# A change to a kernel

A Trainium2 kernel in raw Bass. Each change is traced through the code before it is run; then its result is given, and at the end why.

## The inputs

The reference program's inputs, by name, type and shape:

~~~text
L0_attn_hidden_states: float32 [8, 512, 512]
L0_attn_Wq: float32 [512, 2048]
L0_attn_Wk: float32 [512, 512]
L0_attn_Wv: float32 [512, 512]
L0_attn_Wo: float32 [2048, 512]
L0_ffn_router_w: float32 [32, 512]
L0_ffn_e_bias: float32 [32]
L0_ffn_W_gate: float32 [32, 512, 256]
L0_ffn_W_up: float32 [32, 512, 256]
L0_ffn_W_down: float32 [32, 256, 512]
L0_ffn_shared_gate: float32 [512, 512]
L0_ffn_shared_up: float32 [512, 512]
L0_ffn_shared_down: float32 [512, 512]
~~~

## The kernel

This version passes the check below. Parts that the changes do not touch are left out, as marked.

~~~python
from contextlib import ExitStack
import concourse.bass as bass
import numpy as np
from concourse import mybir
P = 128
F32 = mybir.dt.float32
BF16 = mybir.dt.bfloat16
FP16 = mybir.dt.float16
I32 = mybir.dt.int32
U32 = mybir.dt.uint32
ALU = mybir.AluOpType
ACT = mybir.ActivationFunctionType
AX_X = mybir.AxisListType.X
DM = 512
DC = DM // P
HEADS = 16
KV = 4
G = HEADS // KV
DH = 128
HALF = DH // 2
SEQ = 512
NT = SEQ // P
SUB = 32
NSUB = P // SUB
EPS = 1e-5
GATE_NORM = 16.0
ROPE_THETA = 10000.0
HUGE = 3.0e38
NEG = -1.0e30
THREE = ((0, 0), (0, 1), (1, 0))
X_SCALE = 2.0 ** 10
W_SCALE = 2.0 ** 10
O_SCALE = 2.0 ** 8
def attention_phase(nc, x, w_q, w_k, w_v, w_o, consts, x2, acc, rows):
    B = x.shape[0]
    QK = (G + 1) * DH
    with ExitStack() as ctx:
        def sb(name, shape, dt=F32):
            return ctx.enter_context(nc.sbuf_tensor(name, shape, dt))
        def sem(name):
            return ctx.enter_context(nc.semaphore(name))
# ... lines 42 to 87 left out
        qkv_ps = ctx.enter_context(nc.psum_tensor("qkv_ps", [P, 2 * 512], F32))
        tr_ps = [ctx.enter_context(nc.psum_tensor(f"tr_ps{n}", [P, 512], F32)) for n in range(2)]
        score_ps = [ctx.enter_context(nc.psum_tensor(f"score_ps{n}", [P, 512], F32)) for n in range(2)]
        out_ps = ctx.enter_context(nc.psum_tensor("out_ps", [P, 512], F32))
        prob_ps = [out_ps, ctx.enter_context(nc.psum_tensor("prob_ps", [P, 512], F32))]
        loaded = sem("constants_loaded")
# ... lines 94 to 100 left out
        table_cleared = sem("table_cleared")
# ... lines 102 to 152 left out
        PROJECTION = (0, 1, 3, 2)
        ALL_LOADS = 16 * 5
# ... lines 155 to 158 left out
        STAGES = len(stage)
# ... lines 160 to 181 left out
        def _(sp):
            sp.dma_start(x_in[:], x[0].rearrange("(i p) d -> p i d", p=P)).then_inc(x_loaded, 16)
            sp.dma_start(rope[:], consts["rope"].rearrange("(i p) a d -> p i a d", p=P)).then_inc(loaded, 16)
            for to, name in ((ident, "ident"), (upto, "upto"), (beyond, "beyond"), (keep, "keep")):
                sp.dma_start(to[:], consts[name]).then_inc(loaded, 16)
            for n in range(DC):
                sp.dma_start(stage[n], w_q[n * P:(n + 1) * P, :]).then_inc(stage_loaded[n], 16)
            for n, w in ((DC, w_k), (DC + 1, w_v)):
                sp.dma_start(stage[n].rearrange("p (c n) -> p c n", c=DC), w.rearrange("(c p) n -> p c n", p=P)).then_inc(stage_loaded[n], 16)
            for n in range(DC):
                sp.wait_ge(w_low, min(n + 2, DC + 1))
                sp.dma_start(wo_stage[n].rearrange("p (h n) -> p h n", h=G),
                             w_o[n * G * DH:(n + 1) * G * DH, :].rearrange("(h p) n -> p h n", p=P)).then_inc(stage_loaded[n + 1], 16)
            sp.wait_ge(w_low, STAGES + DC)
            sp.dma_start(x_acc[:], x[0].rearrange("(i p) d -> p i d", p=P)).then_inc(acc_loaded, 16)
            T, cap = B * SEQ, capacity(B * SEQ)
            sp.dma_start(rows.rearrange("(e c) n -> e c n", c=cap),
                         consts["empty"].unsqueeze(0).to_broadcast([E_, cap, ROW])).then_inc(table_cleared, 16)
            sp.dma_start(acc[T:T + cap, :], consts["empty"][:, 0:DM]).then_inc(table_cleared, 16)
            def next_in(b):
                sp.wait_ge(xn_turned, NT * b)
                sp.dma_start(x_in[:], x[b].rearrange("(i p) d -> p i d", p=P)).then_inc(x_loaded, 16)
            def store(b):
                for n in range(2):
                    sp.wait_ge(x2_added[n], KV * (NT // 2) * (b + 1))
                sp.dma_start(x2[b].rearrange("(i p) d -> p i d", p=P), x_acc[:]).then_inc(x2_stored, 16)
            def next_acc(b):
                sp.wait_ge(x2_stored, 16 * b)
                sp.dma_start(x_acc[:], x[b].rearrange("(i p) d -> p i d", p=P)).then_inc(acc_loaded, 16)
            if B > 1:
                next_in(1)
            if B > 2:
                with sp.Fori(0, B - 2) as b:
                    next_in(b + 2)
                    store(b)
                    next_acc(b + 1)
            if B > 1:
                store(B - 2)
                next_acc(B - 1)
            store(B - 1)
            sp.wait_ge(x2_stored, 16 * B)
            sp.wait_ge(table_cleared, 32)
        @block.gpsimd
        def _(pool):
            pool.wait_ge(loaded, ALL_LOADS)
            def rope_sines(a, i):
                pool.wait_ge(qk_ready, a + 1)
# ... lines 229 to 823 left out
E_ = 32
GROUPS = 8
TOP_GROUPS = 3
K = 4
FF = 256
FC = FF // P
SH = 512
SC = SH // P
ROUTE_SCALE = 2.5
FAR = 1.0e6
PICKED = -1.0e30
H_SCALE = 2.0 ** 6
def capacity(tokens):
    return -(-5 * tokens // (4 * E_))
def slot_tiles(cap):
    n = -(-cap // P)
    assert cap % n == 0
    return n, cap // n
AT_TOKEN = DM
AT_WEIGHTS = DM + 1
AT_SLOTS = AT_WEIGHTS + K
ROW = DM + 16
SETS = 5
class Held:
    def __init__(self, nc, ctx, cap):
        n_ct, ct = slot_tiles(cap)
        def sb(name, shape, dt=F32):
            return ctx.enter_context(nc.sbuf_tensor("held_" + name, shape, dt))
        self.room = sb("expert_w", [P, SETS, 3, DC * FF])
        self.ident = sb("ident", [P, P])
        self.own = sb("own", [ct, n_ct, E_])
        self.up_loaded = [ctx.enter_context(nc.semaphore(f"expert_up_loaded{n}")) for n in range(SETS)]
        self.down_loaded = [ctx.enter_context(nc.semaphore(f"expert_down_loaded{n}")) for n in range(SETS)]
    def gate(self, n):
        return self.room[:, n, 0, :].rearrange("p (c i) -> p c i", c=DC)
    def up(self, n):
        return self.room[:, n, 1, :].rearrange("p (c i) -> p c i", c=DC)
    def down(self, n):
        return self.room[:, n, 2, :].rearrange("p (c d) -> p c d", c=FC)
    def tail_room(self, n):
        flat = self.room[:, SETS - 2:SETS, :, :].rearrange("p n m w -> p (n m w)")
        return flat[:, n * 4 * DM:(n + 1) * 4 * DM].rearrange("p (r d) -> p r d", d=DM)
def load_expert(eng, held, w_gate, w_up, w_down, e):
    n = e % SETS
    eng.dma_start(held.gate(n), w_gate[e].rearrange("(c p) i -> p c i", p=P)).then_inc(held.up_loaded[n], 16)
    eng.dma_start(held.up(n), w_up[e].rearrange("(c p) i -> p c i", p=P)).then_inc(held.up_loaded[n], 16)
    eng.dma_start(held.down(n), w_down[e].rearrange("(c p) d -> p c d", p=P)).then_inc(held.down_loaded[n], 16)
def routing_phase(nc, x2, router_w, e_bias, shared_gate, shared_up, shared_down, consts, acc_dram, rows_dram, held,
                  w_gate, w_up, w_down):
    B = x2.shape[0]
    T = B * SEQ
    cap = capacity(T)
    GE = E_ // GROUPS
    RING = 3
    PICK_STEPS = 19
    PLACE_STEPS = 9
    with ExitStack() as ctx:
        def sb(name, shape, dt=F32):
            return ctx.enter_context(nc.sbuf_tensor("r_" + name, shape, dt))
        def sem(name):
            return ctx.enter_context(nc.semaphore("r_" + name))
        ident = held.ident
        before = sb("before", [P, P])
        before_b = sb("before_b", [P, P], BF16)
        ones_b = sb("ones_b", [P, P], BF16)
# ... lines 889 to 891 left out
        first = sb("first", [P, E_])
        which = sb("which", [P, E_])
        lower = sb("lower", [P, GROUPS, GROUPS])
        token = sb("token", [P, T // P])
        raw = [held.tail_room(n) for n in range(3)]
        turned_w = [[sb(f"w_t{n}_{part}", [P, 4, DM], FP16) for part in ("high", "low")] for n in range(3)]
        sg, su, sd = turned_w
        xr = [sb(f"xr{n}", [P, NT, DM]) for n in range(RING)]
# ... lines 900 to 926 left out
        picked = sb("picked", [P, NT, E_])
# ... lines 928 to 931 left out
        over = sb("over", [P, NT, E_])
        slot = sb("slot", [P, NT, E_])
# ... lines 934 to 937 left out
        tr_ps = [ctx.enter_context(nc.psum_tensor(f"r_tr_ps{n}", [P, 512], F32)) for n in range(2)]
        gate_ps = [ctx.enter_context(nc.psum_tensor(f"r_gate_ps{n}", [P, 512], F32)) for n in range(2)]
        up_ps = [ctx.enter_context(nc.psum_tensor(f"r_up_ps{n}", [P, 512], F32)) for n in range(2)]
        down_ps = gate_ps
        lg_ps = ctx.enter_context(nc.psum_tensor("r_lg_ps", [P, NT, E_], F32))
        pos_ps = ctx.enter_context(nc.psum_tensor("r_pos_ps", [P, NT, E_], F32))
        loaded = sem("loaded")
        cast = sem("cast")
        rw_turned = sem("rw_turned")
# ... lines 947 to 950 left out
        w_ready = sem("w_ready")
# ... lines 952 to 960 left out
        base_stored = sem("base_stored")
# ... lines 962 to 973 left out
        places_done = sem("places_done")
        place_step = sem("place_step")
        slots_step = sem("slots_step")
        slots_ready = sem("slots_ready")
        rest_cleared = sem("rest_cleared")
        token_copied = sem("token_copied")
        scattered = sem("scattered")
        ALL_LOADS = 16 * 9
        ONE_SCATTER = 16 * NT * K
        block = ctx.enter_context(nc.Block())
        @block.sync
        def _(sp):
            def load_x(b):
                sp.dma_start(xr[b % RING][:], x2[b].rearrange("(i p) d -> p i d", p=P)).then_inc(x_loaded[b % RING], 16)
            load_x(0)
            for to, name in ((ident, "ident"), (before, "before")):
                sp.dma_start(to[:], consts[name]).then_inc(loaded, 16)
            for to, w in zip(raw, (shared_gate, shared_up, shared_down)):
                sp.dma_start(to, w.rearrange("(r p) n -> p r n", p=P)).then_inc(shared_loaded, 16)
            sp.dma_start(rw[:], router_w).then_inc(loaded, 16)
            sp.dma_start(bias[:], e_bias.partition_broadcast(P)).then_inc(loaded, 16)
            sp.dma_start(first[:], consts["first"].partition_broadcast(P)).then_inc(loaded, 16)
            sp.dma_start(which[:], consts["which"].partition_broadcast(P)).then_inc(loaded, 16)
            sp.dma_start(lower[:], consts["lower"].partition_broadcast(P)).then_inc(loaded, 16)
            sp.dma_start(token[:], consts["token"]).then_inc(loaded, 16)
            sp.dma_start(held.own[:], consts["own"]).then_inc(loaded, 16)
            for b in range(1, min(RING, B)):
                load_x(b)
            for b in range(B):
                if b == max(B - 3, 0):
                    sp.wait_ge(w_ready, 12)
                    for e in range(SETS):
                        load_expert(sp, held, w_gate, w_up, w_down, e)
                sp.wait_ge(summed, NT * (b + 1))
                sp.dma_start(acc_dram[b * SEQ:(b + 1) * SEQ, :].rearrange("(i p) d -> p i d", p=P), xr[b % RING][:]).then_inc(base_stored, 16)
                if b + RING < B:
                    sp.wait_ge(base_stored, 16 * (b + 1))
                    load_x(b + RING)
            sp.wait_ge(base_stored, 16 * B)
        @block.gpsimd
        def _(pool):
            pool.wait_ge(loaded, ALL_LOADS)
            def y_low(b):
                for i in range(NT):
                    t = slice(i * P, (i + 1) * P)
                    if b >= 2:
                        pool.wait_ge(up_done, SC * (b - 1))
                    pool.wait_ge(y_high_ready, NT * b + i + 1)
                    nc.gpsimd.tensor_tensor(y_part[b % 2][1][:, :, t], y_t[:, :, t], y_part[b % 2][0][:, :, t],
                                            ALU.subtract).then_inc(y_low_ready, 1)
            def h_low(b, f):
                if b:
                    pool.wait_ge(down_done, NT * b)
                pool.wait_ge(h_high_ready, SC * b + f + 1)
                nc.gpsimd.tensor_tensor(h_part[1][:, f, :], h[:, f, :], h_part[0][:, f, :], ALU.subtract).then_inc(h_low_ready, 1)
            def copy_tokens(b):
                if b >= RING:
                    pool.wait_ge(scattered, ONE_SCATTER * (b - RING + 1))
                nc.gpsimd.tensor_copy(yn[b % RING][:, :, AT_TOKEN:AT_TOKEN + 1],
                                      token[:, b * NT:(b + 1) * NT].unsqueeze(2)).then_inc(token_copied, 1)
            def scatter(b, some):
                pool.wait_ge(rest_cleared, RING)
                pool.wait_ge(token_copied, b + 1)
                pool.wait_ge(yn_ready, NT * (b + 1))
                pool.wait_ge(slots_ready, b + 1)
                for n in some:
                    i, k = n // K, n % K
                    pool.indirect_dma_start(rows_dram, bass.IndirectOffsetOnAxis(ap=sk_i[:, i, k:k + 1], axis=0),
                                            yn[b % RING][:, i, :], None, bounds_check=E_ * cap - 1,
                                            oob_is_err=False).then_inc(scattered, 16)
            for n in range(RING):
                nc.gpsimd.memset(yn[n][:, :, AT_SLOTS + K:ROW], 0.0).then_inc(rest_cleared, 1)
            y_low(0)
            for b in range(B):
                if b < B - 1:
                    y_low(b + 1)
                copy_tokens(b)
                h_low(b, 0)
                scatter(b, range(0, 3))
                h_low(b, 1)
                scatter(b, range(3, 9))
                h_low(b, 2)
                scatter(b, range(9, 10))
                h_low(b, 3)
                scatter(b, range(10, NT * K))
            pool.wait_ge(scattered, ONE_SCATTER * B)
# ... lines 1060 to 1143 left out
        def _(pe):
# ... lines 1145 to 1176 left out
            def places(b):
                pe.wait_ge(picks_ready, b + 1)
                if b:
                    pe.wait_ge(place_step, PLACE_STEPS * b)
                for i in range(NT):
                    nc.tensor.matmul(pos_ps[:, i, :], before_b[:], picked_b[:, i, :], start=True, stop=False)
                    for other in range(i):
                        nc.tensor.matmul(pos_ps[:, i, :], ones_b[:], picked_b[:, other, :], start=False, stop=False)
                    ins = nc.tensor.matmul(pos_ps[:, i, :], ones_b[:], seen_b[:], start=False, stop=True)
                ins.then_inc(places_done, 1)
            def gate_up(b, f):
                m = SC * b + f
                if f < 2:
                    if b:
                        pe.wait_ge(summed, NT * b - 1 + f)
                        pe.wait_ge(h_step, 2 * SC * b)
                else:
                    pe.wait_ge(h_step, 2 * (m - 1))
                pe.wait_ge(y_low_ready, NT * (b + 1))
                for w, ps, done in ((sg, gate_ps, gate_done), (su, up_ps, up_done)):
                    for d in range(DC):
                        for n, (y_, w_) in enumerate(THREE):
                            ins = nc.tensor.matmul(ps[f % 2][:], w[w_][:, d, f * P:(f + 1) * P], y_part[b % 2][y_][:, d, :],
                                                   start=(d == 0 and n == 0), stop=(d == DC - 1 and n == 2))
                    ins.then_inc(done, 1)
# ... lines 1202 to 1209 left out
            logits(0)
            pe.wait_ge(w_ready, 12)
            for b in range(B):
                gate_up(b, 0)
                if b + 1 < B:
                    turn(b + 1)
                if b:
# ... lines 1217 to 1236 left out
        def _(dve):
# ... lines 1238 to 1267 left out
            def step(ins):
                nonlocal steps
                steps += 1
                ins.then_inc(pick_step, 1)
                dve.wait_ge(pick_step, PICK_STEPS * now + steps)
            def tt(out, a, c, op):
                return nc.vector.tensor_tensor(out, a, c, op)
            def over_tiles(t):
                return t.unsqueeze(1).to_broadcast([P, NT, E_])
# ... lines 1277 to 1316 left out
            def count_picks(b):
                if b:
                    dve.wait_ge(places_done, b)
                step(nc.vector.tensor_reduce(picked[:], hot[:].rearrange("p i k e -> p i e k"), AX_X, ALU.add))
                nc.vector.tensor_copy(seen_b[:], seen[:])
                step(nc.vector.tensor_copy(picked_b[:], picked[:]))
                step(nc.vector.tensor_reduce(seen_now[:], picked[:].rearrange("p i e -> p e i"), AX_X, ALU.add))
                tt(seen[:], seen[:], seen_now[:], ALU.add).then_inc(picks_ready, 1)
            def placing(b):
                def step(ins, n):
                    ins.then_inc(place_step, 1)
                    dve.wait_ge(place_step, PLACE_STEPS * b + n)
                if b >= RING:
                    dve.wait_ge(scattered, ONE_SCATTER * (b - RING + 1))
                step(tt(prod[:], hot[:], score[:].unsqueeze(2).to_broadcast([P, NT, K, E_]), ALU.mult), 1)
                step(nc.vector.tensor_reduce(wk[:], prod[:], AX_X, ALU.add), 2)
                step(nc.vector.tensor_reduce(wsum[:], wk[:], AX_X, ALU.add), 3)
                step(nc.vector.tensor_scalar(wsum[:], wsum[:], 1e-20, None, ALU.add), 4)
                step(nc.vector.reciprocal(wsum[:], wsum[:]), 5)
                step(tt(wk[:], wk[:], wsum[:].unsqueeze(2).to_broadcast([P, NT, K]), ALU.mult), 6)
                nc.vector.tensor_scalar(yn[b % RING][:, :, AT_WEIGHTS:AT_WEIGHTS + K], wk[:], ROUTE_SCALE / (H_SCALE * W_SCALE),
                                        None, ALU.mult)
            def slots(b):
                def step(ins, n):
                    ins.then_inc(place_step, 1)
                    dve.wait_ge(place_step, PLACE_STEPS * b + n)
                dve.wait_ge(places_done, b + 1)
                if b:
                    dve.wait_ge(scattered, ONE_SCATTER * b)
                nc.vector.tensor_scalar(over[:], pos_ps[:], float(cap), FAR, ALU.is_ge, ALU.mult)
                step(tt(slot[:], pos_ps[:], over_tiles(first[:]), ALU.add), 7)
                step(tt(slot[:], slot[:], over[:], ALU.add), 8)
                step(tt(prod[:], hot[:], slot[:].unsqueeze(2).to_broadcast([P, NT, K, E_]), ALU.mult), 9)
                sk = yn[b % RING][:, :, AT_SLOTS:AT_SLOTS + K]
                nc.vector.tensor_reduce(sk, prod[:], AX_X, ALU.add).then_inc(slots_step, 1)
                dve.wait_ge(slots_step, b + 1)
                nc.vector.tensor_copy(sk_i[:], sk).then_inc(slots_ready, 1)
            def silu_product(b, f):
                m = SC * b + f
                dve.wait_ge(sig_ready, m + 1)
                nc.vector.tensor_tensor(sig[:, f % 2, :], sig[:, f % 2, :], gate_ps[f % 2][:], ALU.mult).then_inc(h_step, 1)
                dve.wait_ge(h_step, 2 * m + 1)
                dve.wait_ge(up_done, m + 1)
                if b:
                    dve.wait_ge(h_low_ready, SC * b)
                nc.vector.scalar_tensor_tensor(out=h[:, f, :], in0=sig[:, f % 2, :], scalar=O_SCALE / (X_SCALE * W_SCALE) ** 2,
                                               in1=up_ps[f % 2][:], op0=ALU.mult, op1=ALU.mult).then_inc(h_step, 1)
# ... lines 1364 to 1391 left out
            for b in range(B):
                if b:
                    placing(b)
                silu_product(b, 0)
                if b:
                    slots(b)
                else:
                    picks(0)
# ... lines 1400 to 1405 left out
                if not b:
                    placing(0)
                    slots(0)
                if b + 1 < B:
                    group_scores(b + 1)
                    best_groups(b + 1)
                silu_product(b, 2)
# ... lines 1413 to 1416 left out
                    count_picks(b + 1)
                for i in range(NT):
                    residual(b, i)
def expert_phase(nc, T, w, rows_dram, acc_dram, out, held):
    cap = capacity(T)
    n_ct, ct = slot_tiles(cap)
    XS = 4
    w_gate, w_up, w_down = w
    out_rows = out.rearrange("b t d -> (b t) d")
    with ExitStack() as ctx:
        def sb(name, shape, dt=F32):
            return ctx.enter_context(nc.sbuf_tensor("e_" + name, shape, dt))
        def sem(name):
            return ctx.enter_context(nc.semaphore("e_" + name))
        def sems(name, n):
            return [sem(f"{name}{i}") for i in range(n)]
        def banks(name):
            return [ctx.enter_context(nc.psum_tensor(f"e_{name}{n}", [P, 512], F32)) for n in range(2)]
        ident = held.ident
        mine = [sb(f"mine{n}", [ct, n_ct, K]) for n in range(XS)]
        share = [sb(f"share{n}", [ct, n_ct]) for n in range(XS)]
        goal = [sb(f"goal{n}", [ct, n_ct], I32) for n in range(XS)]
        xg = [sb(f"xg{n}", [ct, n_ct, ROW]) for n in range(XS)]
        yo = [sb(f"yo{n}", [ct, n_ct, DM]) for n in range(XS)]
        wg_part, wu_part, wd_part = ([[sb(f"{name}{n}_{part}", shape, FP16) for part in ("high", "low")] for n in range(2)]
# ... lines 1442 to 1455 left out
        mine_step = sem("mine_step")
        share_ready = sem("share_ready")
        added = sem("added")
        copied_out = sem("copied_out")
        turned = sem("turned")
        xp_ready = sem("xp_ready")
        gate_done = sem("gate_done")
# ... lines 1463 to 1465 left out
        down_done = sem("down_done")
        yo_ready = sem("yo_ready")
        ONE_ADD = 16 * n_ct
        def copy_half(eng, n):
            part = slice(n * T // 2, (n + 1) * T // 2)
            eng.dma_start(out_rows[part].rearrange("(p r) d -> p (r d)", p=P),
                          acc_dram[part].rearrange("(p r) d -> p (r d)", p=P)).then_inc(copied_out, 16)
        block = ctx.enter_context(nc.Block())
        @block.sync
        def _(sp):
            def load_x(e):
                if e >= XS:
                    sp.wait_ge(turned, n_ct * (e - XS + 1))
                    sp.wait_ge(share_ready, e - XS + 1)
                sp.dma_start(xg[e % XS][:], rows_dram[e * cap:(e + 1) * cap, :].rearrange("(j p) d -> p j d", p=ct)).then_inc(x_loaded[e % XS], 16)
            for e in range(XS):
                load_x(e)
            for e in range(XS, E_):
                if e >= SETS:
                    sp.wait_ge(w_low, 3 * (e - SETS + 1))
                    load_expert(sp, held, w_gate, w_up, w_down, e)
                load_x(e)
            sp.wait_ge(added, ONE_ADD * E_)
            copy_half(sp, 0)
            sp.wait_ge(copied_out, 32)
        @block.gpsimd
        def _(pool):
            def weigh(e):
                n = e % XS
                pool.wait_ge(x_loaded[n], 16 * (e // XS + 1))
                if e >= XS:
                    pool.wait_ge(yo_ready, n_ct * (e - XS + 1))
                    pool.wait_ge(added, ONE_ADD * (e - XS + 1))
                for j in range(n_ct):
                    ins = nc.gpsimd.tensor_scalar(mine[n][:, j, :], xg[n][:, j, AT_SLOTS:AT_SLOTS + K], held.own[:, j, e:e + 1], None,
                                                  ALU.is_equal)
                ins.then_inc(mine_step, 1)
                pool.wait_ge(mine_step, 3 * e + 1)
                nc.gpsimd.tensor_tensor(mine[n][:], mine[n][:], xg[n][:, :, AT_WEIGHTS:AT_WEIGHTS + K], ALU.mult).then_inc(mine_step, 1)
                pool.wait_ge(mine_step, 3 * e + 2)
                nc.gpsimd.tensor_tensor(mine[n][:, :, 0:2], mine[n][:, :, 0:2], mine[n][:, :, 2:4], ALU.add).then_inc(mine_step, 1)
                pool.wait_ge(mine_step, 3 * e + 3)
                nc.gpsimd.tensor_tensor(share[n][:].unsqueeze(2), mine[n][:, :, 0:1], mine[n][:, :, 1:2], ALU.add)
                nc.gpsimd.tensor_copy(goal[n][:].unsqueeze(2), xg[n][:, :, AT_TOKEN:AT_TOKEN + 1]).then_inc(share_ready, 1)
            def add(e):
                n = e % XS
                pool.wait_ge(share_ready, e + 1)
                if e:
                    pool.wait_ge(added, ONE_ADD * e)
                pool.wait_ge(yo_ready, n_ct * (e + 1))
                for j in range(n_ct):
                    pool.indirect_dma_start(acc_dram, bass.IndirectOffsetOnAxis(ap=goal[n][:, j:j + 1], axis=0), yo[n][:, j, :], None,
                                            bounds_check=T + cap - 1, oob_is_err=True, compute_op=ALU.add).then_inc(added, 16)
            for e in range(2):
                weigh(e)
            for e in range(E_):
                if e + 2 < E_:
                    weigh(e + 2)
                add(e)
            pool.wait_ge(added, ONE_ADD * E_)
        @block.scalar
        def _(act):
            act.preload_act_table_set("sigmoid_and_others")
            def up_high(e):
                act.wait_ge(held.up_loaded[e % SETS], 32 * (e // SETS + 1))
                if e >= 2:
                    act.wait_ge(up_done, e - 1)
                for whole, part in ((held.gate(e % SETS), wg_part), (held.up(e % SETS), wu_part)):
                    nc.scalar.activation(part[e % 2][0][:], whole, ACT.Copy, scale=W_SCALE).then_inc(w_high, 1)
            def down_high(e):
                act.wait_ge(held.down_loaded[e % SETS], 16 * (e // SETS + 1))
                if e >= 2:
                    act.wait_ge(down_done, n_ct * (e - 1))
                nc.scalar.activation(wd_part[e % 2][0][:], held.down(e % SETS), ACT.Copy, scale=W_SCALE).then_inc(w_high, 1)
            def copy_turned(e):
                for j in range(n_ct):
                    act.wait_ge(turned, n_ct * e + j + 1)
                    nc.scalar.activation(xp_t[e % 2][0][:, :, j * ct:(j + 1) * ct],
                                         tr_ps[j % 2][:, 0:DC * ct].rearrange("p (c t) -> p c t", c=DC),
                                         ACT.Copy, scale=X_SCALE).then_inc(x_high_ready, 1)
            def copy_down(e):
                act.wait_ge(share_ready, e + 1)
                if e >= XS:
                    act.wait_ge(added, ONE_ADD * (e - XS + 1))
                for j in range(n_ct):
                    act.wait_ge(down_done, n_ct * e + j + 1)
                    nc.scalar.activation(yo[e % XS][:, j, :], down_ps[j % 2][0:ct, :], ACT.Copy,
                                         scale=share[e % XS][:, j:j + 1]).then_inc(yo_ready, 1)
            up_high(0)
            copy_turned(0)
            for e in range(E_):
                down_high(e)
                if e + 1 < E_:
                    up_high(e + 1)
                    copy_turned(e + 1)
                act.wait_ge(gate_done, e + 1)
                if e >= 2:
                    act.wait_ge(h_step, 2 * (e - 1))
                nc.scalar.activation(sig[e % 2][:], by_chunk(gate_ps[e % 2]), ACT.Sigmoid,
                                     scale=1.0 / (X_SCALE * W_SCALE)).then_inc(sig_ready, 1)
                if e:
                    copy_down(e - 1)
                act.wait_ge(h_step, 2 * (e + 1))
                nc.scalar.copy(h_part[e % 2][0][:], h[e % 2][:]).then_inc(h_high_ready, 1)
            copy_down(E_ - 1)
            act.wait_ge(added, ONE_ADD * E_)
            copy_half(act, 1)
            act.wait_ge(copied_out, 32)
        @block.vector
        def _(dve):
            def low(part, whole, scale):
                return nc.vector.scalar_tensor_tensor(out=part[1], in0=whole, scalar=scale, in1=part[0], op0=ALU.mult,
                                                      op1=ALU.subtract)
            def up_low(e):
                if e >= 2:
                    dve.wait_ge(up_done, e - 1)
                for m, (whole, part) in enumerate(((held.gate(e % SETS), wg_part), (held.up(e % SETS), wu_part))):
                    dve.wait_ge(w_high, 3 * e + m + 1)
                    low([t[:] for t in part[e % 2]], whole, W_SCALE).then_inc(w_low, 1)
            def down_low(e):
                if e >= 2:
                    dve.wait_ge(down_done, n_ct * (e - 1))
                dve.wait_ge(w_high, 3 * e + 3)
                low([t[:] for t in wd_part[e % 2]], held.down(e % SETS), W_SCALE).then_inc(w_low, 1)
            def x_low(e):
                for j in range(n_ct):
                    dve.wait_ge(x_high_ready, n_ct * e + j + 1)
                    low([t[:, :, j * ct:(j + 1) * ct] for t in xp_t[e % 2]],
                        tr_ps[j % 2][:, 0:DC * ct].rearrange("p (c t) -> p c t", c=DC), X_SCALE).then_inc(xp_ready, 1)
            up_low(0)
            x_low(0)
            for e in range(E_):
                down_low(e)
                if e + 1 < E_:
                    up_low(e + 1)
                    x_low(e + 1)
                dve.wait_ge(sig_ready, e + 1)
                nc.vector.tensor_tensor(sig[e % 2][:], sig[e % 2][:], by_chunk(gate_ps[e % 2]), ALU.mult).then_inc(h_step, 1)
                dve.wait_ge(h_step, 2 * e + 1)
                dve.wait_ge(up_done, e + 1)
                nc.vector.scalar_tensor_tensor(out=h[e % 2][:], in0=sig[e % 2][:], scalar=H_SCALE / (X_SCALE * W_SCALE) ** 2,
                                               in1=by_chunk(up_ps[e % 2]), op0=ALU.mult, op1=ALU.mult).then_inc(h_step, 1)
                dve.wait_ge(h_high_ready, e + 1)
                nc.vector.tensor_tensor(h_part[e % 2][1][:], h[e % 2][:], h_part[e % 2][0][:], ALU.subtract).then_inc(h_low_ready, 1)
        @block.tensor
        def _(pe):
            def turn(e):
                n = e % XS
                pe.wait_ge(x_loaded[n], 16 * (e // XS + 1))
                for j in range(n_ct):
                    if n_ct * e + j >= 2:
                        pe.wait_ge(xp_ready, n_ct * e + j - 1)
                    for d in range(DC):
                        ins = nc.tensor.transpose(tr_ps[j % 2][:, d * ct:(d + 1) * ct], xg[n][:, j, d * P:(d + 1) * P],
                                                  ident[0:ct, 0:ct])
                    ins.then_inc(turned, 1)
            def gate_up(e):
                pe.wait_ge(xp_ready, n_ct * (e + 1))
                pe.wait_ge(w_low, 3 * e + 2)
                if e >= 2:
                    pe.wait_ge(h_step, 2 * (e - 1))
                for w_part, ps, done in ((wg_part, gate_ps, gate_done), (wu_part, up_ps, up_done)):
                    for f in range(FC):
                        for d in range(DC):
                            for m, (x_, w_) in enumerate(THREE):
                                ins = nc.tensor.matmul(ps[e % 2][:, f * cap:(f + 1) * cap], w_part[e % 2][w_][:, d, f * P:(f + 1) * P],
                                                       xp_t[e % 2][x_][:, d, :], start=(d == 0 and m == 0),
                                                       stop=(d == DC - 1 and m == 2))
                    ins.then_inc(done, 1)
            def down(e):
                pe.wait_ge(h_low_ready, e + 1)
                pe.wait_ge(w_low, 3 * e + 3)
                for j in range(n_ct):
                    if n_ct * e + j >= 2:
                        pe.wait_ge(yo_ready, n_ct * e + j - 1)
                    for f in range(FC):
                        for m, (h_, w_) in enumerate(THREE):
                            ins = nc.tensor.matmul(down_ps[j % 2][0:ct, :], h_part[e % 2][h_][:, f, j * ct:(j + 1) * ct],
                                                   wd_part[e % 2][w_][:, f, :], start=(f == 0 and m == 0),
                                                   stop=(f == FC - 1 and m == 2))
                    ins.then_inc(down_done, 1)
            turn(0)
            for e in range(E_):
                gate_up(e)
                if e + 1 < E_:
                    turn(e + 1)
                if e:
                    down(e - 1)
            down(E_ - 1)
# ... lines 1655 to 1665 left out
def host_constants2(T):
    cap = capacity(T)
    at = np.arange(P)
    c = host_constants()
    c["before"] = (at[:, None] < at[None, :]).astype(np.float32)
    c["first"] = (np.arange(E_) * cap).astype(np.float32)
    c["which"] = np.arange(E_).astype(np.float32)
    g = np.arange(GROUPS)
    c["lower"] = (g[None, :] < g[:, None]).astype(np.float32)
    c["token"] = (np.arange(T // P)[None, :] * P + at[:, None]).astype(np.float32)
    n_ct, ct = slot_tiles(cap)
    slot = np.arange(E_)[None, None, :] * cap + np.arange(n_ct)[None, :, None] * ct + np.arange(ct)[:, None, None]
    c["own"] = slot.astype(np.float32)
    empty = np.zeros((cap, ROW), np.float32)
    empty[:, AT_TOKEN] = T + np.arange(cap)
    empty[:, AT_SLOTS:AT_SLOTS + K] = -1.0
    c["empty"] = empty
    return c
def block_kernel(nc, a, consts, out):
    x = a["L0_attn_hidden_states"]
    B = x.shape[0]
    T = B * SEQ
    cap = capacity(T)
    def scratch(name, shape, dt=F32):
        return nc.dram_tensor(name, shape, dt, kind="Internal").ap()
    x2 = scratch("x2", [B, SEQ, DM])
    acc = scratch("acc", [B * SEQ + cap, DM])
    rows = scratch("rows", [E_ * cap, ROW])
    attention_phase(nc, x, a["L0_attn_Wq"], a["L0_attn_Wk"], a["L0_attn_Wv"], a["L0_attn_Wo"], consts, x2, acc, rows)
    with ExitStack() as ctx:
        held = Held(nc, ctx, cap)
        w = [a[f"L0_ffn_W_{name}"] for name in ("gate", "up", "down")]
        routing_phase(nc, x2, a["L0_ffn_router_w"], a["L0_ffn_e_bias"], a["L0_ffn_shared_gate"], a["L0_ffn_shared_up"],
                      a["L0_ffn_shared_down"], consts, acc, rows, held, *w)
        expert_phase(nc, T, w, rows, acc, out, held)
_INS = ["L0_attn_hidden_states", "L0_attn_Wq", "L0_attn_Wk", "L0_attn_Wv", "L0_attn_Wo", "L0_ffn_router_w",
        "L0_ffn_e_bias", "L0_ffn_W_gate", "L0_ffn_W_up", "L0_ffn_W_down", "L0_ffn_shared_gate", "L0_ffn_shared_up",
        "L0_ffn_shared_down"]
def kernel(**inputs):
# ... lines 1705 to 1707 left out
    arrays, ins, consts = {}, {}, {}
    for name in _INS:
        a = np.ascontiguousarray(inputs[name])
        arrays[f"in_{name}_dram"] = a
        ins[name] = nc.dram_tensor(f"in_{name}_dram", a.shape, mybir.dt.from_np(a.dtype), kind="ExternalInput").ap()
    shape = inputs["L0_attn_hidden_states"].shape
    for name, a in host_constants2(shape[0] * shape[1]).items():
        arrays[f"const_{name}_dram"] = a
        consts[name] = nc.dram_tensor(f"const_{name}_dram", a.shape, mybir.dt.from_np(a.dtype), kind="ExternalInput").ap()
    out = nc.dram_tensor("out_0_dram", shape, F32, kind="ExternalOutput").ap()
# ... lines 1718 to 1721 left out
~~~

## The check

Each version is built for the chip and then run in the instruction-level simulator with its race detector on. The run must end, and the outputs must be finite and agree with the reference within bounds. A version can fail by a data race, a semaphore race, a deadlock, NaN or inf, wrong values, a read of memory that it has not written, or a refusal by the build. The simulator fills memory that was never written with NaN and refuses most reads of bytes that still belong to an earlier tile. The race detector takes semaphore waits and drains, with what follows from them, as order. Queue order serves between TensorE's matmuls and transposes, except in the row-tile case below; on another engine it does not order a compute instruction's write after an earlier compute instruction's read, whatever the distance. It also counts as data races, when nothing orders them, two engines on one PSUM bank and 32-partition quadrant, reads included; two matmuls from different row tiles of one tiling mode into one bank and quadrant; and two Pool instructions in which different Q7 cores both read or both write the same 16 partitions, the cores being counted from each operand's start partition. A wait on an engine's compute instruction covers its earlier compute instructions. Most reads of SBUF or PSUM bytes last written under another tensor's name are refused, padding included.

## Change 1, to the kernel above

~~~diff
--- before.py
+++ after.py
@@ -31,7 +31,7 @@
 X_SCALE = 2.0 ** 10
 W_SCALE = 2.0 ** 10
 O_SCALE = 2.0 ** 8
-def attention_phase(nc, x, w_q, w_k, w_v, w_o, consts, x2, acc, rows):
+def attention_phase(nc, x, w_q, w_k, w_v, w_o, consts, x2, rows):
     B = x.shape[0]
     QK = (G + 1) * DH
     with ExitStack() as ctx:
@@ -194,10 +194,9 @@
                              w_o[n * G * DH:(n + 1) * G * DH, :].rearrange("(h p) n -> p h n", p=P)).then_inc(stage_loaded[n + 1], 16)
             sp.wait_ge(w_low, STAGES + DC)
             sp.dma_start(x_acc[:], x[0].rearrange("(i p) d -> p i d", p=P)).then_inc(acc_loaded, 16)
-            T, cap = B * SEQ, capacity(B * SEQ)
+            cap = capacity(B * SEQ)
             sp.dma_start(rows.rearrange("(e c) n -> e c n", c=cap),
                          consts["empty"].unsqueeze(0).to_broadcast([E_, cap, ROW])).then_inc(table_cleared, 16)
-            sp.dma_start(acc[T:T + cap, :], consts["empty"][:, 0:DM]).then_inc(table_cleared, 16)
             def next_in(b):
                 sp.wait_ge(xn_turned, NT * b)
                 sp.dma_start(x_in[:], x[b].rearrange("(i p) d -> p i d", p=P)).then_inc(x_loaded, 16)
@@ -220,7 +219,7 @@
                 next_acc(B - 1)
             store(B - 1)
             sp.wait_ge(x2_stored, 16 * B)
-            sp.wait_ge(table_cleared, 32)
+            sp.wait_ge(table_cleared, 16)
         @block.gpsimd
         def _(pool):
             pool.wait_ge(loaded, ALL_LOADS)
@@ -842,7 +841,9 @@
 AT_TOKEN = DM
 AT_WEIGHTS = DM + 1
 AT_SLOTS = AT_WEIGHTS + K
+AT_EMPTY = AT_SLOTS + K
 ROW = DM + 16
+NEAR = 2
 SETS = 5
 class Held:
     def __init__(self, nc, ctx, cap):
@@ -852,6 +853,7 @@
         self.room = sb("expert_w", [P, SETS, 3, DC * FF])
         self.ident = sb("ident", [P, P])
         self.own = sb("own", [ct, n_ct, E_])
+        self.filler = sb("filler", [ct, E_])
         self.up_loaded = [ctx.enter_context(nc.semaphore(f"expert_up_loaded{n}")) for n in range(SETS)]
         self.down_loaded = [ctx.enter_context(nc.semaphore(f"expert_down_loaded{n}")) for n in range(SETS)]
     def gate(self, n):
@@ -868,7 +870,7 @@
     eng.dma_start(held.gate(n), w_gate[e].rearrange("(c p) i -> p c i", p=P)).then_inc(held.up_loaded[n], 16)
     eng.dma_start(held.up(n), w_up[e].rearrange("(c p) i -> p c i", p=P)).then_inc(held.up_loaded[n], 16)
     eng.dma_start(held.down(n), w_down[e].rearrange("(c p) d -> p c d", p=P)).then_inc(held.down_loaded[n], 16)
-def routing_phase(nc, x2, router_w, e_bias, shared_gate, shared_up, shared_down, consts, acc_dram, rows_dram, held,
+def routing_phase(nc, x2, router_w, e_bias, shared_gate, shared_up, shared_down, consts, out_rows, rows_dram, held,
                   w_gate, w_up, w_down):
     B = x2.shape[0]
     T = B * SEQ
@@ -893,6 +895,12 @@
         which = sb("which", [P, E_])
         lower = sb("lower", [P, GROUPS, GROUPS])
         token = sb("token", [P, T // P])
+        n_ct, ct = slot_tiles(cap)
+        nth = sb("nth", [P, ct])
+        free_b = sb("free_b", [P, NEAR, E_], BF16)
+        reached = sb("reached", [P, NEAR, E_])
+        within = held.room[:, SETS - 2, :, :].rearrange("p m w -> p (m w)").bitcast(BF16)[:, 0:NEAR * E_ * ct].rearrange(
+            "p (i e r) -> p i e r", i=NEAR, e=E_)
         raw = [held.tail_room(n) for n in range(3)]
         turned_w = [[sb(f"w_t{n}_{part}", [P, 4, DM], FP16) for part in ("high", "low")] for n in range(3)]
         sg, su, sd = turned_w
@@ -940,7 +948,10 @@
         up_ps = [ctx.enter_context(nc.psum_tensor(f"r_up_ps{n}", [P, 512], F32)) for n in range(2)]
         down_ps = gate_ps
         lg_ps = ctx.enter_context(nc.psum_tensor("r_lg_ps", [P, NT, E_], F32))
-        pos_ps = ctx.enter_context(nc.psum_tensor("r_pos_ps", [P, NT, E_], F32))
+        place_ps = ctx.enter_context(nc.psum_tensor("r_place_ps", [P, 512], F32))
+        pos_ps = place_ps[:, 0:NT * E_].rearrange("p (i e) -> p i e", e=E_)
+        free_ps = place_ps[:, NT * E_:(NT + NEAR) * E_].rearrange("p (i e) -> p i e", e=E_)
+        filler_ps = place_ps[0:ct, (NT + NEAR) * E_:(NT + 2 * NEAR) * E_].rearrange("p (e i) -> p e i", i=NEAR)
         loaded = sem("loaded")
         cast = sem("cast")
         rw_turned = sem("rw_turned")
@@ -974,11 +985,15 @@
         places_done = sem("places_done")
         place_step = sem("place_step")
         slots_step = sem("slots_step")
+        reached_ready = sem("reached_ready")
+        within_ready = sem("within_ready")
+        fillers_counted = sem("fillers_counted")
+        filler_ready = sem("filler_ready")
         slots_ready = sem("slots_ready")
         rest_cleared = sem("rest_cleared")
         token_copied = sem("token_copied")
         scattered = sem("scattered")
-        ALL_LOADS = 16 * 9
+        ALL_LOADS = 16 * 10
         ONE_SCATTER = 16 * NT * K
         block = ctx.enter_context(nc.Block())
         @block.sync
@@ -995,6 +1010,7 @@
             sp.dma_start(first[:], consts["first"].partition_broadcast(P)).then_inc(loaded, 16)
             sp.dma_start(which[:], consts["which"].partition_broadcast(P)).then_inc(loaded, 16)
             sp.dma_start(lower[:], consts["lower"].partition_broadcast(P)).then_inc(loaded, 16)
+            sp.dma_start(nth[:], consts["places"].partition_broadcast(P)).then_inc(loaded, 16)
             sp.dma_start(token[:], consts["token"]).then_inc(loaded, 16)
             sp.dma_start(held.own[:], consts["own"]).then_inc(loaded, 16)
             for b in range(1, min(RING, B)):
@@ -1002,10 +1018,11 @@
             for b in range(B):
                 if b == max(B - 3, 0):
                     sp.wait_ge(w_ready, 12)
+                    sp.wait_ge(fillers_counted, 1)
                     for e in range(SETS):
                         load_expert(sp, held, w_gate, w_up, w_down, e)
                 sp.wait_ge(summed, NT * (b + 1))
-                sp.dma_start(acc_dram[b * SEQ:(b + 1) * SEQ, :].rearrange("(i p) d -> p i d", p=P), xr[b % RING][:]).then_inc(base_stored, 16)
+                sp.dma_start(out_rows[b * SEQ:(b + 1) * SEQ, :].rearrange("(i p) d -> p i d", p=P), xr[b % RING][:]).then_inc(base_stored, 16)
                 if b + RING < B:
                     sp.wait_ge(base_stored, 16 * (b + 1))
                     load_x(b + RING)
@@ -1178,12 +1195,25 @@
                 pe.wait_ge(picks_ready, b + 1)
                 if b:
                     pe.wait_ge(place_step, PLACE_STEPS * b)
+                if b == 1:
+                    pe.wait_ge(filler_ready, 1)
                 for i in range(NT):
                     nc.tensor.matmul(pos_ps[:, i, :], before_b[:], picked_b[:, i, :], start=True, stop=False)
                     for other in range(i):
                         nc.tensor.matmul(pos_ps[:, i, :], ones_b[:], picked_b[:, other, :], start=False, stop=False)
                     ins = nc.tensor.matmul(pos_ps[:, i, :], ones_b[:], seen_b[:], start=False, stop=True)
+                if not b:
+                    for i in range(NEAR):
+                        for other in range(i):
+                            nc.tensor.matmul(free_ps[:, i, :], ones_b[:], free_b[:, other, :], start=(other == 0), stop=False)
+                        ins = nc.tensor.matmul(free_ps[:, i, :], before_b[:], free_b[:, i, :], start=(i == 0), stop=True)
                 ins.then_inc(places_done, 1)
+            def count_fillers():
+                pe.wait_ge(within_ready, NEAR)
+                for i in range(NEAR):
+                    for e in range(E_):
+                        ins = nc.tensor.matmul(filler_ps[:, e, i:i + 1], within[:, i, e, :], ones_b[:, 0:1], start=True, stop=True)
+                ins.then_inc(fillers_counted, 1)
             def gate_up(b, f):
                 m = SC * b + f
                 if f < 2:
@@ -1210,6 +1240,8 @@
             logits(0)
             pe.wait_ge(w_ready, 12)
             for b in range(B):
+                if b == min(1, B - 1):
+                    count_fillers()
                 gate_up(b, 0)
                 if b + 1 < B:
                     turn(b + 1)
@@ -1318,6 +1350,8 @@
                 if b:
                     dve.wait_ge(places_done, b)
                 step(nc.vector.tensor_reduce(picked[:], hot[:].rearrange("p i k e -> p i e k"), AX_X, ALU.add))
+                if not b:
+                    nc.vector.tensor_scalar(free_b[:], picked[:, 0:NEAR, :], -1.0, 1.0, ALU.mult, ALU.add)
                 nc.vector.tensor_copy(seen_b[:], seen[:])
                 step(nc.vector.tensor_copy(picked_b[:], picked[:]))
                 step(nc.vector.tensor_reduce(seen_now[:], picked[:].rearrange("p i e -> p e i"), AX_X, ALU.add))
@@ -1343,14 +1377,24 @@
                 dve.wait_ge(places_done, b + 1)
                 if b:
                     dve.wait_ge(scattered, ONE_SCATTER * b)
-                nc.vector.tensor_scalar(over[:], pos_ps[:], float(cap), FAR, ALU.is_ge, ALU.mult)
-                step(tt(slot[:], pos_ps[:], over_tiles(first[:]), ALU.add), 7)
+                nc.vector.tensor_scalar(over[:], pos_ps, float(cap), FAR, ALU.is_ge, ALU.mult)
+                step(tt(slot[:], pos_ps, over_tiles(first[:]), ALU.add), 7)
                 step(tt(slot[:], slot[:], over[:], ALU.add), 8)
                 step(tt(prod[:], hot[:], slot[:].unsqueeze(2).to_broadcast([P, NT, K, E_]), ALU.mult), 9)
                 sk = yn[b % RING][:, :, AT_SLOTS:AT_SLOTS + K]
                 nc.vector.tensor_reduce(sk, prod[:], AX_X, ALU.add).then_inc(slots_step, 1)
                 dve.wait_ge(slots_step, b + 1)
                 nc.vector.tensor_copy(sk_i[:], sk).then_inc(slots_ready, 1)
+            def fillers_within():
+                dve.wait_ge(w_ready, 12)
+                tt(reached[:], free_ps, free_b[:], ALU.add).then_inc(reached_ready, 1)
+                dve.wait_ge(reached_ready, 1)
+                for i in range(NEAR):
+                    tt(within[:, i, :, :], reached[:, i, :].unsqueeze(2).to_broadcast([P, E_, ct]),
+                       nth[:].unsqueeze(1).to_broadcast([P, E_, ct]), ALU.is_le).then_inc(within_ready, 1)
+            def fillers():
+                dve.wait_ge(fillers_counted, 1)
+                nc.vector.tensor_reduce(held.filler[:], filler_ps, AX_X, ALU.add).then_inc(filler_ready, 1)
             def silu_product(b, f):
                 m = SC * b + f
                 dve.wait_ge(sig_ready, m + 1)
@@ -1393,6 +1437,8 @@
                 if b:
                     placing(b)
                 silu_product(b, 0)
+                if b == min(1, B - 1):
+                    fillers()
                 if b:
                     slots(b)
                 else:
@@ -1406,6 +1452,7 @@
                 if not b:
                     placing(0)
                     slots(0)
+                    fillers_within()
                 if b + 1 < B:
                     group_scores(b + 1)
                     best_groups(b + 1)
@@ -1417,7 +1464,7 @@
                     count_picks(b + 1)
                 for i in range(NT):
                     residual(b, i)
-def expert_phase(nc, T, w, rows_dram, acc_dram, out, held):
+def expert_phase(nc, T, w, rows_dram, out, held):
     cap = capacity(T)
     n_ct, ct = slot_tiles(cap)
     XS = 4
@@ -1456,7 +1503,6 @@
         mine_step = sem("mine_step")
         share_ready = sem("share_ready")
         added = sem("added")
-        copied_out = sem("copied_out")
         turned = sem("turned")
         xp_ready = sem("xp_ready")
         gate_done = sem("gate_done")
@@ -1466,10 +1512,6 @@
         down_done = sem("down_done")
         yo_ready = sem("yo_ready")
         ONE_ADD = 16 * n_ct
-        def copy_half(eng, n):
-            part = slice(n * T // 2, (n + 1) * T // 2)
-            eng.dma_start(out_rows[part].rearrange("(p r) d -> p (r d)", p=P),
-                          acc_dram[part].rearrange("(p r) d -> p (r d)", p=P)).then_inc(copied_out, 16)
         block = ctx.enter_context(nc.Block())
         @block.sync
         def _(sp):
@@ -1486,8 +1528,6 @@
                     load_expert(sp, held, w_gate, w_up, w_down, e)
                 load_x(e)
             sp.wait_ge(added, ONE_ADD * E_)
-            copy_half(sp, 0)
-            sp.wait_ge(copied_out, 32)
         @block.gpsimd
         def _(pool):
             def weigh(e):
@@ -1506,7 +1546,9 @@
                 nc.gpsimd.tensor_tensor(mine[n][:, :, 0:2], mine[n][:, :, 0:2], mine[n][:, :, 2:4], ALU.add).then_inc(mine_step, 1)
                 pool.wait_ge(mine_step, 3 * e + 3)
                 nc.gpsimd.tensor_tensor(share[n][:].unsqueeze(2), mine[n][:, :, 0:1], mine[n][:, :, 1:2], ALU.add)
-                nc.gpsimd.tensor_copy(goal[n][:].unsqueeze(2), xg[n][:, :, AT_TOKEN:AT_TOKEN + 1]).then_inc(share_ready, 1)
+                nc.gpsimd.scalar_tensor_tensor(out=goal[n][:].unsqueeze(2), in0=xg[n][:, :, AT_EMPTY:AT_EMPTY + 1],
+                                               scalar=held.filler[:, e:e + 1], in1=xg[n][:, :, AT_TOKEN:AT_TOKEN + 1],
+                                               op0=ALU.mult, op1=ALU.add).then_inc(share_ready, 1)
             def add(e):
                 n = e % XS
                 pool.wait_ge(share_ready, e + 1)
@@ -1514,8 +1556,8 @@
                     pool.wait_ge(added, ONE_ADD * e)
                 pool.wait_ge(yo_ready, n_ct * (e + 1))
                 for j in range(n_ct):
-                    pool.indirect_dma_start(acc_dram, bass.IndirectOffsetOnAxis(ap=goal[n][:, j:j + 1], axis=0), yo[n][:, j, :], None,
-                                            bounds_check=T + cap - 1, oob_is_err=True, compute_op=ALU.add).then_inc(added, 16)
+                    pool.indirect_dma_start(out_rows, bass.IndirectOffsetOnAxis(ap=goal[n][:, j:j + 1], axis=0), yo[n][:, j, :], None,
+                                            bounds_check=T - 1, oob_is_err=True, compute_op=ALU.add).then_inc(added, 16)
             for e in range(2):
                 weigh(e)
             for e in range(E_):
@@ -1568,9 +1610,6 @@
                 act.wait_ge(h_step, 2 * (e + 1))
                 nc.scalar.copy(h_part[e % 2][0][:], h[e % 2][:]).then_inc(h_high_ready, 1)
             copy_down(E_ - 1)
-            act.wait_ge(added, ONE_ADD * E_)
-            copy_half(act, 1)
-            act.wait_ge(copied_out, 32)
         @block.vector
         def _(dve):
             def low(part, whole, scale):
@@ -1670,6 +1709,7 @@
     c["before"] = (at[:, None] < at[None, :]).astype(np.float32)
     c["first"] = (np.arange(E_) * cap).astype(np.float32)
     c["which"] = np.arange(E_).astype(np.float32)
+    c["places"] = np.arange(slot_tiles(cap)[1]).astype(np.float32)
     g = np.arange(GROUPS)
     c["lower"] = (g[None, :] < g[:, None]).astype(np.float32)
     c["token"] = (np.arange(T // P)[None, :] * P + at[:, None]).astype(np.float32)
@@ -1677,7 +1717,7 @@
     slot = np.arange(E_)[None, None, :] * cap + np.arange(n_ct)[None, :, None] * ct + np.arange(ct)[:, None, None]
     c["own"] = slot.astype(np.float32)
     empty = np.zeros((cap, ROW), np.float32)
-    empty[:, AT_TOKEN] = T + np.arange(cap)
+    empty[:, AT_EMPTY] = 1.0
     empty[:, AT_SLOTS:AT_SLOTS + K] = -1.0
     c["empty"] = empty
     return c
@@ -1689,15 +1729,14 @@
     def scratch(name, shape, dt=F32):
         return nc.dram_tensor(name, shape, dt, kind="Internal").ap()
     x2 = scratch("x2", [B, SEQ, DM])
-    acc = scratch("acc", [B * SEQ + cap, DM])
     rows = scratch("rows", [E_ * cap, ROW])
-    attention_phase(nc, x, a["L0_attn_Wq"], a["L0_attn_Wk"], a["L0_attn_Wv"], a["L0_attn_Wo"], consts, x2, acc, rows)
+    attention_phase(nc, x, a["L0_attn_Wq"], a["L0_attn_Wk"], a["L0_attn_Wv"], a["L0_attn_Wo"], consts, x2, rows)
     with ExitStack() as ctx:
         held = Held(nc, ctx, cap)
         w = [a[f"L0_ffn_W_{name}"] for name in ("gate", "up", "down")]
         routing_phase(nc, x2, a["L0_ffn_router_w"], a["L0_ffn_e_bias"], a["L0_ffn_shared_gate"], a["L0_ffn_shared_up"],
-                      a["L0_ffn_shared_down"], consts, acc, rows, held, *w)
-        expert_phase(nc, T, w, rows, acc, out, held)
+                      a["L0_ffn_shared_down"], consts, out.rearrange("b t d -> (b t) d"), rows, held, *w)
+        expert_phase(nc, T, w, rows, out, held)
 _INS = ["L0_attn_hidden_states", "L0_attn_Wq", "L0_attn_Wk", "L0_attn_Wv", "L0_attn_Wo", "L0_ffn_router_w",
         "L0_ffn_e_bias", "L0_ffn_W_gate", "L0_ffn_W_up", "L0_ffn_W_down", "L0_ffn_shared_gate", "L0_ffn_shared_up",
         "L0_ffn_shared_down"]
~~~

### Trace

1. The diff, in order.
- `attention_phase`: `acc` argument and its filler DMA removed; the `table_cleared` wait goes 32 → 16.
- Constants: `AT_EMPTY = AT_SLOTS + K` = DM+9, and `NEAR = 2`. `Held` gains `filler` [ct, 32].
- Routing SBUF: `nth`, `free_b`, `reached`, and `within`, a bf16 view of room set 3.
- Routing PSUM: `place_ps` [P,512] holds `pos_ps` (columns 0:128), `free_ps` (128:192) and `filler_ps` (192:256).
- Semaphores `reached_ready`, `within_ready`, `fillers_counted`, `filler_ready`; `ALL_LOADS` 9 → 10; a load of `nth`.
- SP waits `fillers_counted` before the expert loads, and the base is stored to `out_rows`.
- PE: free counts in `places(0)`, a `filler_ready` wait in `places(1)`, and `count_fillers`.
- DVE: `free_b`, `fillers_within`, `fillers`.
- Expert phase: final copies removed; goal = empty * filler + token; adds go to `out_rows`, bound T-1.
- Host: `places`; `empty` carries a flag instead of token numbers.

2. Load and clear counts. The loads on `loaded` are ident, before, rw, bias, first, which, lower, nth, token, own: ten, 160 in all, which matches `16 * 10`. `table_cleared` has one DMA left and waits 16. `T` is no longer used in the attention hunk, and `cap` still is.

3. Does `within` fit and is its room free? One set is 3*1024 fp32 = 12288 bytes, or 6144 bf16. `within` needs 2*32*ct. For B = 4 or 8, cap is 80 or 160, and ct is 80, giving 5120 elements. The shared weights were staged in sets 3 and 4. `fillers_within` waits `w_ready` 12, the count SP already requires before it overwrites this room. After the PE reads, SP waits `fillers_counted` 1 before `load_expert` reaches set 3. The bytes PE reads are all written by the two DVE comparisons under the same tensor.

4. `free_b` and `places(0)`. `picked` is completed by a `step` wait before `free_b` reads it. `picks_ready`, on a later DVE instruction after further steps, covers the write for PE. For i=0, one matmul has start=True. For i=1, `other`=0 starts the group and the `before_b` matmul has start=False. No other group is open between them, so the clearing of the whole bank's bits that the Trainium skill's PSUM page describes destroys no partial sum. `places_done` rises after the last of them.

5. The filler arithmetic. `free_ps + free_b` is an inclusive count of non-pickers. A place r counts tokens whose inclusive count is ≤ r, which gives the index of the r-th free token (counting from 0). Adding the two tile counts gives a token number in 0..256. With an empty slot, the expert's picks c are below cap ≤ 160, so at least 97 of 256 tokens are free, above ct = 80. The index is then below 256, hence below T. An overfull expert may produce 256, but its rows have flag 0: the Pool memset from `AT_SLOTS + K`, which equals `AT_EMPTY`, clears it in every `yn` buffer. All products are finite.

6. Bank sharing. DVE reads `pos_ps` in `slots(0)` and `free_ps` in `fillers_within`, whose last increments bring `within_ready` to 2. PE waits 2 before its 64 one-column matmuls into the same bank. DVE reads `filler_ps` only after `fillers_counted` 1. `places(1)` waits `filler_ready` 1 before writing the bank again. `slots(1)` waits `places_done` 2. Each PE/DVE pair is ordered. The matmul outputs are [ct,1], from lhsT [128,ct] and rhs [128,1].

7. Does the new wait chain close a cycle? `count_fillers` stands before `gate_up(1,0)` and needs DVE's iteration 0 up to `fillers_within`, before `group_scores(1)`. Could `places(1)` wait for a DVE that waits for PE's down of sequence 0? `gate_up(1,0)` waits `summed` >= 3, so down(0) must already be issued by then. DVE's `fillers()` follows `silu_product(1,0)`, which needs `gate_up(1,0)`, and PE does not wait on `filler_ready` there. The call site of `places(b)` is in omitted lines. A call after `gate_up(b,0)` fits the printed `slots(b)` position; a call for b=1 before that gate would hang, and nothing printed shows one. SP waits `fillers_counted` at b = max(B-3,0). PE reaches it without needing that SP store: for B=4 the b=0 store is already past, and for B=8 b is 5.

8. B = 1 deserves a line: `count_fillers` would stand before `gate_up(0,0)` while DVE needs that gate first, a cycle. The printed code has multi-sequence loops but does not fix B. The printed inputs give 8 sequences, so this case does not arise in the check.

9. PSUM space: six full banks, `lg_ps` and `place_ps` make eight if each is bank-placed. The view's 256 fp32 columns use 1 KiB. SBUF grows by 320+128+256+128 bytes, small.

10. The DVE operands. `reached` takes one PSUM and one SBUF input, within the limit of one PSUM tensor input. `reached_ready` is waited before `reached` is read. Both comparisons write disjoint halves. `filler_ps` is reduced over i into [ct,32]. `nth` is loaded from a vector of ct values; DVE's own load wait is in omitted lines.

11. Expert goal. Rows in `rows` are cleared with flag 1 and token 0, so goal = `filler[:, e]`; scattered rows give flag 0 and their own token. `held.filler` is written in the previous block, and `held` outlives it. The Pool operands are all SBUF, start at partition 0, and the scalar is [ct,1]. The Trainium skill does not say whether this three-operand form is accepted on Pool; its listed Pool limit is PSUM access. `share_ready` on this instruction still covers the earlier share write.

12. Duplicate destinations. The DMA page of the Trainium skill warns that repeated indices in one scatter lose additions. Within one DMA, filler tokens are distinct by r and are not pickers of e, so they cannot equal a real row. Across j, for n_ct = 2, `filler[:, e]` is shared: if c < 80, both tiles contain fillers at the same r, and the two add DMAs are issued with no wait between them. This would be an unordered read-modify-write of the same row. Their addends are share 0 times a finite value, so no value is harmed, but a detector that follows rows could object. Mean picks are T*4/32 = 512 for T=4096, against the 80 needed. An expert under 80 is unlikely. With n_ct = 1 the case does not arise. Across experts, `added` is waited.

13. Output order. Every row of `out` is stored by base DMAs, all waited by `base_stored, 16 * B`, before the expert block. Each add is waited by Pool and SP at the end. The removed ACT waits served only its removed copy. Indices stay ≤ T-1, so the tighter bound holds.

14. Weighing. The riskiest new access is the shared bank, closed by `pe.wait_ge(within_ready, NEAR)` and `pe.wait_ge(filler_ready, 1)`. The room reuse is closed by `sp.wait_ge(fillers_counted, 1)`. The remaining doubts are two-tile filler overlap for a rarely picked expert, the omitted `places` call site and Pool acceptance of the new instruction. The forecast is a pass.

Verdict before the run: it passes the check (chance of passing: 74 in 100).

### Result

The version was refused by the build.

~~~text
ValueError: I-39862: Engine Pool is invalid for TensorScalarPtr instruction. Must be DVE. A scalar_tensor_tensor runs only on the Vector engine (DVE), and the compiler refuses the program. Use nc.vector.scalar_tensor_tensor
  line 1739, in block_kernel: expert_phase(nc, T, w, rows, out, held)
  line 1531, in expert_phase: @block.gpsimd
  line 1562, in _: weigh(e)
  line 1549, in weigh: nc.gpsimd.scalar_tensor_tensor(out=goal[n][:].unsqueeze(2), in0=xg[n][:, :, AT_EMPTY:AT_EMPTY + 1],
~~~

## Trying a fix

The build names engine Pool, instruction TensorScalarPtr, and the call in `weigh(e)` at line 1549: `nc.gpsimd.scalar_tensor_tensor(out=goal[n][:].unsqueeze(2), ...)`. The change put it where a Pool `tensor_copy` stood, to form empty * filler + token, and that three-operand instruction exists only on the Vector engine. It is the only printed `gpsimd` use of it. Step 11 left its acceptance on Pool open. A repair has to supply the same product and sum for `goal[n]`, with a wait or an explicit drain between any dependent steps and `share_ready` last. Moving it to DVE would need new cross-engine counts. On Pool, `tensor_scalar`, `tensor_tensor` and `tensor_copy` already build, and the existing `mine_step` waits can separate them, with the flag column of `xg[n]` holding the intermediate values.

~~~diff
--- before.py
+++ after.py
@@ -1537,4 +1537,6 @@
                     pool.wait_ge(yo_ready, n_ct * (e - XS + 1))
                     pool.wait_ge(added, ONE_ADD * (e - XS + 1))
+                place = xg[n][:, :, AT_EMPTY:AT_EMPTY + 1]
+                nc.gpsimd.tensor_scalar(place, place, held.filler[:, e:e + 1], None, ALU.mult)
                 for j in range(n_ct):
                     ins = nc.gpsimd.tensor_scalar(mine[n][:, j, :], xg[n][:, j, AT_SLOTS:AT_SLOTS + K], held.own[:, j, e:e + 1], None,
@@ -1542,4 +1544,5 @@
                 ins.then_inc(mine_step, 1)
                 pool.wait_ge(mine_step, 3 * e + 1)
+                nc.gpsimd.tensor_tensor(place, place, xg[n][:, :, AT_TOKEN:AT_TOKEN + 1], ALU.add)
                 nc.gpsimd.tensor_tensor(mine[n][:], mine[n][:], xg[n][:, :, AT_WEIGHTS:AT_WEIGHTS + K], ALU.mult).then_inc(mine_step, 1)
                 pool.wait_ge(mine_step, 3 * e + 2)
@@ -1547,7 +1550,5 @@
                 pool.wait_ge(mine_step, 3 * e + 3)
                 nc.gpsimd.tensor_tensor(share[n][:].unsqueeze(2), mine[n][:, :, 0:1], mine[n][:, :, 1:2], ALU.add)
-                nc.gpsimd.scalar_tensor_tensor(out=goal[n][:].unsqueeze(2), in0=xg[n][:, :, AT_EMPTY:AT_EMPTY + 1],
-                                               scalar=held.filler[:, e:e + 1], in1=xg[n][:, :, AT_TOKEN:AT_TOKEN + 1],
-                                               op0=ALU.mult, op1=ALU.add).then_inc(share_ready, 1)
+                nc.gpsimd.tensor_copy(goal[n][:].unsqueeze(2), place).then_inc(share_ready, 1)
             def add(e):
                 n = e % XS
~~~

The product precedes the instruction that raises `mine_step` to 3e+1, the sum follows that wait, and the copy follows the wait for 3e+3, so every dependent pair is ordered with no count changed. `turn` reads only columns below DM, and the next load of `xg[n]` waits for `share_ready`. No space is added. What remains is a fault the refusal hid: the shared PSUM bank, or overlapping filler rows of two add DMAs. A pass is the likelier outcome. Chance of passing: 82 in 100.

The patched version failed with a data race.

~~~text
RaceCondition: Single-core race (core 0)
READ(out_0_dram) without proper synchronization with prior op WRITE(out_0_dram) that updates e_added to 48, but this READ only waited on e_added >= 32. Both are SDMA packets (numbered per (queue, engine) ring, over the whole run, in the order their producers registered them): prior is packet #130 on SWDGE queue 0 (qPoolDynamic) engine 0; current is packet #131 on SWDGE queue 0 (qPoolDynamic) engine 0: same ring (engine 0), but no packet from #130 up to (not including) #131 carries DMB, and a bit on the later packet itself orders nothing before it. Remedy: DMB on the earlier packet (or one betw [cut]
[cut]
~~~

### A second try, on top of the first

The refusal is gone, so the first cause was right; the race it hid now shows. The detail of the message is cut. The prior write takes `e_added` to 48 and the read waited only for 32. With `n_ct` = 2, expert 0 ends at 32, so 48 is expert 1's tile 0 and the reader is tile 1. Step 12 named the case: `held.filler[:, e:e + 1]` serves both tiles, so below 80 picks both hold an empty slot at one r and address one row of `out`. The removed token numbers T + slot were distinct. Each accumulate reads its row, and one ring orders no read after an earlier write. A repair needs a wait between the tiles' adds; distinct fillers for 160 places would outgrow one room set: 2\*32\*160 = 10240 bf16 against 6144.

~~~diff
--- before.py
+++ after.py
@@ -1558,4 +1558,6 @@
                 pool.wait_ge(yo_ready, n_ct * (e + 1))
                 for j in range(n_ct):
+                    if j:
+                        pool.wait_ge(added, ONE_ADD * e + 16 * j)
                     pool.indirect_dma_start(out_rows, bass.IndirectOffsetOnAxis(ap=goal[n][:, j:j + 1], axis=0), yo[n][:, j, :], None,
                                             bounds_check=T - 1, oob_is_err=True, compute_op=ALU.add).then_inc(added, 16)
~~~

Before tile 1 is issued, Pool now waits for 32e + 16, which is 48 for expert 1, so the whole of tile 0 has landed. Earlier experts are already counted by `ONE_ADD * e`, and the later increment comes after the wait, so the count is sound. Nothing tile 0 needs stands behind this wait, so no cycle arises. Fillers within one tile are distinct non-pickers. A hidden range or value fault remains possible, but a pass is likely. Chance of passing: 90 in 100.

The patched version passed the check.

The run confirms that the refusal by the build and the data race are both gone; it did not test the first patch's hunks apart, and the patched version was not run on a chip. The wait cures the overlap: it orders two adds that can reach one row. It gives up the overlap of the two tiles' adds. "A repair needs a wait" is false: separate fillers per tile would also do, with those of tile 1 counted over the next 256 tokens, 2\*(2\*32\*80) = 10240 bf16 in all, and these fit in sets 3 and 4 together, 12288.

## Why change 1 failed

The rule that decides the refusal is the build's: a `scalar_tensor_tensor` is accepted on the Vector engine alone, whatever its operands hold. Before the change the Pool block made the goal with a plain `tensor_copy`, a form that Pool takes.

The second fault has its own rule: an accumulating DMA reads its destination and writes it later, so two that reach the same row need an order between them, such as a wait for the first one's semaphore. The distinct token numbers of empty slots, in the spare rows of `acc`, had protected the two unwaited adds.

On a chip. The build refuses this version, so no program exists and nothing reaches a chip.

The trace in hindsight. Step 11 stood at the fault and let it go. It checked memory and shapes, named PSUM access as the listed Pool limit, and left acceptance open; step 14 filed it as a doubt beneath a pass. The printed code held a hint: in the kernel before the change every printed `scalar_tensor_tensor` was on `nc.vector`, while `y_low` and `h_low` on Pool used `tensor_tensor`. That suggests the rule without proving it; the message states it.

Step 12 found the second fault, that for `n_ct` = 2 both tiles could aim at one row with no wait between the adds, and then called it unlikely. A mean of 512 picks does not bound one expert, and the race at expert 1 bears the overlap out. That the addends are zero settles the values, not the check, which counts the unordered read and write. The wait between the adds in the patched version closes it.

To carry over. When a change puts an instruction on Pool that the printed kernel issues only on the Vector engine, treat its acceptance there as the first open question. `scalar_tensor_tensor` in particular is refused on Pool by the build, whatever its operands. When a change gives up distinct destination rows, look for the accumulating DMAs that relied on them, and do not let an average number of picks stand for a bound.
